# A change to a kernel

A Trainium2 kernel in raw Bass. Each change is traced through the code before it is run; then its result is given, and at the end why.

## The inputs

The reference program's inputs, by name, type and shape:

~~~text
x: float32 [2, 1024, 256]
cond_1024: float32 [2, 256]
L0_attn_Wq: float32 [256, 256]
L0_attn_Wk: float32 [256, 256]
L0_attn_Wv: float32 [256, 256]
L0_attn_conv_q: float32 [256, 4]
L0_attn_conv_k: float32 [256, 4]
L0_attn_conv_v: float32 [256, 4]
L0_attn_Wb: float32 [256, 4]
L0_attn_fir_s: float32 [256, 3]
L0_attn_fir_m: float32 [256, 15]
L0_attn_fir_l: float32 [256, 64]
L0_attn_gW1: float32 [5376, 512]
L0_attn_gb1: float32 [512]
L0_attn_gW2: float32 [512, 20]
L0_attn_gb2: float32 [20]
L0_attn_log_tau: float32 [4]
L0_attn_eps_logit: float32 [4, 5]
L0_attn_norm_w: float32 [64]
L0_attn_Wo: float32 [256, 256]
L0_cond2_W: float32 [256, 512]
L0_cond2_b: float32 [256]
L0_cond2_alpha: float32 [256]
L0_ffn_gate_w: float32 [8, 256]
L0_ffn_gate_b: float32 [8]
L0_ffn_w1: float32 [8, 1024, 256]
L0_ffn_b1: float32 [8, 1024]
L0_ffn_w2: float32 [8, 256, 1024]
L0_ffn_b2: float32 [8, 256]
~~~

## The kernel

This version passes the check below. Parts that the changes do not touch are left out, as marked.

~~~python
from collections import namedtuple
from contextlib import ExitStack
import numpy as np
import concourse.bass as bass
from concourse import mybir
F32 = mybir.dt.float32
ALU = mybir.AluOpType
ACT = mybir.ActivationFunctionType
AX = mybir.AxisListType
P = 128
B, T, D = 2, 1024, 256
C = D // P
J = C * B
H, DV = 4, 64
NP = 5
NS = 4
SUB = 4
# ... lines 18 to 22 left out
CH = 64
CHUNKS = T // CH
HF = 512
E, EH = 8, 1024
N = 512
SEG = 128
BLOCKS = B * T // P + E - 1
# ... lines 30 to 32 left out
def load_and_spike(nc, d, m):
    PARTS = 2
    TU = T // PARTS
    SU = TU * SUB
    UNITS = PARTS * J
    RING = J
    HALF = float(1.5 * 2 ** 23)
    I16 = mybir.dt.int16
    with ExitStack() as own:
        sb = lambda n, s, t=F32: own.enter_context(nc.sbuf_tensor("spike_" + n, s, t))
        sem = lambda n: m.early.enter_context(nc.semaphore("spike_" + n))
# ... lines 44 to 48 left out
        line = [sb(f"line{i}", [P, SUB, TU]) for i in range(2)]
# ... lines 50 to 64 left out
        CHUNKS = W_TILES // W_CHUNK
# ... lines 66 to 74 left out
        w_in = [sem(f"gate_w_in{i}") for i in range(2)]
# ... lines 76 to 257 left out
def project(nc, d, m):
    with ExitStack() as own:
        sb = lambda n, s: own.enter_context(nc.sbuf_tensor("proj_" + n, s, F32))
        sem = lambda n: m.whole.enter_context(nc.semaphore("proj_" + n))
# ... lines 262 to 281 left out
        UNITS = [(i, j) for i in range(3) for j in range(J)]
# ... lines 283 to 285 left out
        TILES = T // P
# ... lines 287 to 337 left out
        def _(act):
# ... lines 339 to 360 left out
            for e in range(2):
                for half in range(2):
                    to = m.beta[e * DV:(e + 1) * DV].rearrange("p (i h) (c b) -> p i h c b", h=2, b=B)
# ... lines 364 to 392 left out
def fir(nc, d, m):
    TILES = B * T // P
# ... lines 395 to 397 left out
    STEP = PER * G
    STEPS = D // STEP
    RING = 3
    S_TAPS = FIR[0]
    with ExitStack() as own:
        sb = lambda n, s: own.enter_context(nc.sbuf_tensor("fir_" + n, s, F32))
        sem = lambda n: m.whole.enter_context(nc.semaphore("fir_" + n))
# ... lines 405 to 408 left out
        v_bank, y_bank, z_bank, s_bank = (
            [own.enter_context(nc.psum_tensor(f"fir_{n}_bank{i}", [P, N], F32)) for i in range(2)] for n in "vyzs")
# ... lines 411 to 418 left out
        LONG_AT = (2, 1)
# ... lines 420 to 444 left out
        def _(pe):
            for i in range(V_BANKS):
                if i >= 2:
                    pe.wait_ge(vt_ready, i - 1)
                for w in range(2 * i, 2 * i + 2):
                    b, t0 = w // CHUNKS, w % CHUNKS * CH
# ... lines 451 to 466 left out
            def turned(n):
# ... lines 468 to 474 left out
            def short_turned(i):
# ... lines 476 to 478 left out
                for a in range(2 * i, 2 * i + 2):
                    b, t0 = divmod(a * P, T)
# ... lines 481 to 510 left out
        def _(dve):
# ... lines 512 to 524 left out
            for n in range(STEPS):
                dve.wait_ge(z_psum, n + 1)
                for f in range(2):
                    for half in range(2):
                        to = m.path[half * CH:(half + 1) * CH, :, LONG_AT[f], n * STEP:(n + 1) * STEP]
# ... lines 530 to 533 left out
def attend(nc, d, m):
    HALF = CHUNKS // 2
    CJ = HALF * J
    BLK = CH // 2
    PER = N // CH
    with ExitStack() as own:
        sb = lambda n, s: own.enter_context(nc.sbuf_tensor("delta_" + n, s, F32))
        sem = lambda n: m.whole.enter_context(nc.semaphore("delta_" + n))
# ... lines 542 to 546 left out
        top = sb("top", [P, CJ, BLK])
# ... lines 548 to 551 left out
        bank = lambda n: own.enter_context(nc.psum_tensor("delta_" + n, [P, N], F32))
# ... lines 553 to 575 left out
        def _(pe):
# ... lines 577 to 639 left out
            def change(n):
# ... lines 641 to 683 left out
        def _(act):
# ... lines 685 to 712 left out
            for n in range(CHUNKS):
# ... lines 714 to 724 left out
                for e in range(2):
                    to = m.path[hd(half), :, NP - 2, :].rearrange("p (b i) (c e v) -> p i e c b v", b=B, c=C, e=2)[:, i, e]
# ... lines 727 to 733 left out
        def _(dve):
            dve.wait_ge(upto_in, 16)
            GROW = 2 * (BLK - 1)
            def fetch(h):
                dve.wait_ge(raw_ready, RAWS * (h + 1))
                if h:
                    dve.wait_ge(inv_scaled, 1)
                for e in range(2):
                    for x in range(2):
                        nc.vector.transpose(below[blk(e, x)].rearrange("p i q -> p i q"),
                                            raw[h][blk(e, x), :, x * BLK:(x + 1) * BLK].rearrange("p n i -> p i n")
                                            ).then_inc(moved, 1)
                nc.vector.transpose(beta[:], m.beta[:, h * HALF:(h + 1) * HALF, :].rearrange("p n j -> p (n j)")
                                    ).then_inc(moved, 1)
                if h:
                    dve.wait_ge(tt_ready, 4)
                    dve.wait_ge(top_ready, 2)
                nc.vector.memset(inv[:], 0.0).then_inc(set_, 1)
                dve.wait_ge(set_, 2 * h + 1)
                nc.vector.memset(inv[:].rearrange("p i c -> p (i c)")[:, ::BLK + 1], 1.0).then_inc(set_, 1)
                dve.wait_ge(moved, 5 * (h + 1))
                nc.vector.tensor_tensor(below[:], below[:], beta[:].unsqueeze(2).broadcast_to([P, BLK, BLK]),
                                        ALU.mult).then_inc(scaled, 1)
                dve.wait_ge(scaled, h + 1)
                dve.wait_ge(set_, 2 * h + 2)
# ... lines 759 to 781 left out
            def local(n):
                dve.wait_ge(l_psum, n + 1)
                nc.vector.tensor_tensor(loc[n % 2][:], l_bank, upto[:].unsqueeze(1).broadcast_to([P, J, CH]),
                                        ALU.mult).then_inc(loc_ready, 1)
# ... lines 786 to 801 left out
def mix(nc, d, m):
    TILES = N // P
    CHUNKS = B * T // N
    PH = NP * H
    with ExitStack() as own:
        sb = lambda n, s: own.enter_context(nc.sbuf_tensor("mix_" + n, s, F32))
        sem = lambda n: m.whole.enter_context(nc.semaphore("mix_" + n))
# ... lines 809 to 816 left out
        b2 = sb("gb2r", [P, PH])
# ... lines 818 to 823 left out
        top = sb("top", [P, TILES * H])
# ... lines 825 to 831 left out
        hid_bank = [own.enter_context(nc.psum_tensor(f"hid_bank{i}", [P, N], F32)) for i in range(2)]
# ... lines 833 to 837 left out
        s = namedtuple("MixSemaphores", names)(*(sem("m_" + n) for n in names))
# ... lines 839 to 843 left out
        def _(sp):
            sp.dma_start(w1h[:], d.gW1[0:D, :].rearrange("(c p) n -> p c n", p=P)).then_inc(s.g_in, 16)
            sp.dma_start(w2[:], d.gW2.rearrange("(f p) n -> p f n", p=P)).then_inc(s.g_in, 16)
            sp.dma_start(wo[:], d.Wo.rearrange("(c p) n -> p c n", p=P)).then_inc(s.g_in, 16)
            for h in range(P // DV):
                sp.dma_start(nw[h * DV:(h + 1) * DV, :], d.norm_w.unsqueeze(1)).then_inc(s.g_in, 16)
            sp.dma_start(b2[:], d.gb2.partition_broadcast(P)).then_inc(s.g_in, 16)
            sp.dma_start(raw[:, 0, 0:H], d.log_tau.partition_broadcast(P)).then_inc(s.g_in, 16)
            sp.dma_start(raw[:, 1, :], d.eps_logit.rearrange("h p -> (h p)").partition_broadcast(P)).then_inc(s.g_in, 16)
            for c in range(C):
                sp.dma_start(m.xT[:, c * B:(c + 1) * B, :], d.xT[c * P:(c + 1) * P]).then_inc(s.x_in, 16)
            sp.wait_ge(s.w1s_scaled, 1)
            sp.dma_start(m.w1s[31:32, :], d.gb1.unsqueeze(0)).then_inc(s.gb1_in, 16)
        @block.gpsimd
        def _(pool):
# ... lines 859 to 863 left out
            def weigh(a):
# ... lines 865 to 868 left out
                nc.gpsimd.tensor_tensor(x, x, w, ALU.mult).then_inc(s.weighted, 1)
# ... lines 870 to 872 left out
        def _(act):
# ... lines 874 to 883 left out
            def gelu(n):
                act.wait_ge(s.st_psum, n + 1)
                nc.scalar.copy(st_t[:], st_bank[:]).then_inc(s.st_ready, 1)
                for f in range(HF // P):
                    act.wait_ge(s.hid_psum, 4 * n + f + 1)
                    nc.scalar.activation(gel[:, f, :], hid_bank[f % 2][:], ACT.Gelu).then_inc(s.gelu_ready, 1)
# ... lines 890 to 899 left out
            def turned_back(a):
                act.wait_ge(s.ot_psum, a + 1)
                k = a % TILES
                nc.scalar.copy(o_t[:, :, k * P:(k + 1) * P],
                               hid_bank[k % 2][:, 0:D].rearrange("p (c t) -> p c t", c=C)).then_inc(s.ot_ready, 1)
# ... lines 905 to 920 left out
        def _(pe):
            def hidden(n):
                b, t0 = where(n)
                pe.wait_ge(s.norm_ready, n + 1)
                pe.wait_ge(s.plain_sums, TILES * (n + 1))
                for k in range(TILES):
                    last = nc.tensor.transpose(st_bank[:, k * P:(k + 1) * P], st[n % 2][:, k, :], m.eye[:])
                last.then_inc(s.st_psum, 1)
                for f in range(HF // P):
                    if n or f >= 2:
                        pe.wait_ge(s.gelu_ready, 4 * n + f - 1)
                    for c in range(C):
                        nc.tensor.matmul(hid_bank[f % 2][:], w1h[:, c, f * P:(f + 1) * P],
                                         m.hs[:, c * B + b, t0:t0 + N], start=(c == 0), stop=False)
                    pe.wait_ge(s.st_ready, n + 1)
                    nc.tensor.matmul(hid_bank[f % 2][:], m.w1s[:, f * P:(f + 1) * P], st_t[:],
                                     start=False, stop=True).then_inc(s.hid_psum, 1)
            def logits(n):
# ... lines 939 to 943 left out
                last.then_inc(s.lg_psum, 1)
# ... lines 945 to 974 left out
        def _(dve):
            dve.wait_ge(s.g_in, LOADS * 16)
            nc.vector.tensor_scalar(m.w1s[0:96, :], m.w1s[0:96, :], 1.0 / DV, None, ALU.mult).then_inc(s.w1s_scaled, 1)
            nc.vector.tensor_scalar(wo[:].rearrange("p c n -> p (c n)"), wo[:].rearrange("p c n -> p (c n)"),
                                    nw[:], None, ALU.mult).then_inc(s.w1s_scaled, 1)
            nc.vector.tensor_scalar(tmp[:, 1, 0:H], raw[:, 0, 0:H], -1.0, None, ALU.mult).then_inc(s.small, 1)
# ... lines 981 to 991 left out
            nc.vector.tensor_copy(by_head(itau[:]), tmp[:, 0, 0:H].unsqueeze(2).broadcast_to([P, H, NP])).then_inc(s.small, 1)
            dve.wait_ge(s.soft_exp, 3)
            nc.vector.tensor_scalar(eps[:], tmp[:, 3, :], 0.2, None, ALU.mult).then_inc(s.small, 1)
            dve.wait_ge(s.small, 7)
            nc.vector.tensor_reduce(tmp[:, 1, 0:H], by_head(eps[:]), AX.X, ALU.add).then_inc(s.small, 1)
            dve.wait_ge(s.small, 8)
            nc.vector.tensor_scalar(tmp[:, 2, 0:H], tmp[:, 1, 0:H], -1.0, 1.0, ALU.mult, ALU.add).then_inc(s.small, 1)
            dve.wait_ge(s.small, 9)
            nc.vector.tensor_copy(by_head(keep[:]), tmp[:, 2, 0:H].unsqueeze(2).broadcast_to([P, H, NP])).then_inc(s.small, 1)
            dve.wait_ge(s.small, 10)
            dve.wait_ge(s.st_set, 4)
            dve.wait_ge(s.x_in, C * 16)
# ... lines 1004 to 1014 left out
            def scores(n):
# ... lines 1016 to 1018 left out
                dve.wait_ge(s.lg_psum, n + 1)
                nc.vector.tensor_tensor(rows(lg), st_bank[:, 0:TILES * PH].rearrange("p (t n) -> p t n", t=TILES),
                                        each(b2), ALU.add).then_inc(s.soft, 1)
                dve.wait_ge(s.soft, SOFT * n + 1)
                nc.vector.tensor_tensor(rows(lg), rows(lg), each(itau), ALU.mult).then_inc(s.soft, 1)
                dve.wait_ge(s.soft, SOFT * n + 2)
                nc.vector.tensor_reduce(top[:], flat, AX.X, ALU.max).then_inc(s.soft, 1)
                dve.wait_ge(s.soft, SOFT * n + 3)
                nc.vector.tensor_tensor(flat, flat, top[:].unsqueeze(2).broadcast_to([P, TILES * H, NP]),
                                        ALU.subtract).then_inc(s.shifted, 1)
            def probs(n):
# ... lines 1030 to 1033 left out
                nc.vector.tensor_reduce(top[:], flat(lg), AX.X, ALU.add).then_inc(s.soft, 1)
                dve.wait_ge(s.soft, SOFT * n + 4)
                nc.vector.reciprocal(top[:], top[:]).then_inc(s.soft, 1)
                dve.wait_ge(s.soft, SOFT * n + 5)
                nc.vector.tensor_tensor(flat(lg), flat(lg), top[:].unsqueeze(2).broadcast_to([P, TILES * H, NP]),
                                        ALU.mult).then_inc(s.soft, 1)
                dve.wait_ge(s.soft, SOFT * n + 6)
                nc.vector.tensor_tensor(rows(lg), rows(lg), each(keep), ALU.mult).then_inc(s.shifted, 1)
# ... lines 1042 to 1050 left out
            def squares(n):
                dve.wait_ge(s.mixed, TILES * (n + 1))
                nc.vector.tensor_tensor(o2[:], o[:], o[:], ALU.mult).then_inc(s.squared, 1)
# ... lines 1054 to 1056 left out
            def normed(n):
# ... lines 1058 to 1061 left out
                nc.vector.tensor_tensor(x, x, rs[:].unsqueeze(2).broadcast_to([P, TILES * H, DV]),
                                        ALU.mult).then_inc(s.on_ready, 1)
            def residual(n):
                b, t0 = where(n)
# ... lines 1066 to 1084 left out
def recur(nc, d, m):
    SWEEPS, TOL = 8, 4e-6
    HALVES = T // N
    UNITS = B * HALVES * C
    ALL = SWEEPS * UNITS
    with ExitStack() as own:
        sb = lambda n, s: own.enter_context(nc.sbuf_tensor("recur_" + n, s, F32))
        sem = lambda n: m.whole.enter_context(nc.semaphore("recur_" + n))
        wg = sb("wg", [P, 2 * C, D])
# ... lines 1094 to 1099 left out
        other = sb("h_other", [P, J, 1 + T])
        step = sb("step", [P, UNITS, N])
        rest = sb("rest", [P, UNITS, N])
        change = sb("change", [P, UNITS, N])
        worst = sb("worst", [P, UNITS])
        fine = sb("fine", [P, UNITS])
# ... lines 1106 to 1115 stand in the diff
        state = (m.h, other)
        RING = 4
        a_bank = bank[:RING]
        j_bank = bank[RING:]
        LAG_F, LAG_R, LAG_SCAN, LAG_ADD = 1, 1, 2, 3
        def unit(u):
            bn, c = divmod(u % UNITS, C)
            b, n = divmod(bn, HALVES)
            return b, n * N, c
        def before(u):
            b, t0, c = unit(u)
            return state[u // UNITS % 2][:, c * B + b, t0:t0 + N]
        def at(u):
            b, t0, c = unit(u)
            return state[u // UNITS % 2][:, c * B + b, 1 + t0:1 + t0 + N]
        def after(u):
            b, t0, c = unit(u)
            return state[(u // UNITS + 1) % 2][:, c * B + b, 1 + t0:1 + t0 + N]
        block = own.enter_context(nc.Block())
        @block.sync
        def _(sp):
            sp.dma_start(wg[:], d.wgT.rearrange("(k p) n -> p k n", p=P)).then_inc(s.w_in, 16)
# ... lines 1138 to 1161 stand in the diff
                if u >= RING:
                    pe.wait_ge(s.f_ready, u - RING + 1)
                nc.tensor.matmul(out, m.eye[:], zw[:, c * B + b, t0:t0 + N], start=True, stop=False)
                pe.wait_ge(s.h_ready, u - u % C + C)
                for k in range(C):
                    last = nc.tensor.matmul(out, wg[:, k, c * P:(c + 1) * P],
                                            state[u // UNITS % 2][:, k * B + b, t0:t0 + N], start=False,
                                            stop=(k == C - 1))
                last.then_inc(s.a_psum, 1)
            pe.wait_ge(s.fine_ready, 1)
            nc.tensor.matmul(bank[0][:, 0:UNITS], m.ones[:], fine[:], start=True, stop=True).then_inc(s.fine_psum, 1)
            pe.wait_ge(s.verdict, 3)
            apart = pe.value_load(found_int[0:1, 0:1], min_val=0, max_val=1)
            with pe.If(apart > 0):
                with pe.Fori(0, T) as t:
                    pe.wait_ge(s.seq_h, t + 1)
                    for c in range(C):
                        for k in range(C):
                            last = nc.tensor.matmul(bank[0][:, c * B:(c + 1) * B], wg[:, k, c * P:(c + 1) * P],
                                                    m.h[:, k * B:(k + 1) * B, bass.ds(t, 1)].rearrange("p b o -> p (b o)"),
# ... lines 1182 to 1185 left out
        def _(act):
            act.wait_ge(s.w_in, W_IN)
            for u in range(UNITS):
                b, t0, c = unit(u)
                j = c * B + b
                nc.scalar.activation(m.h[:, j, 1 + t0:1 + t0 + N], m.xT[:, j, t0:t0 + N], ACT.Tanh,
                                     scale=0.5).then_inc(s.h_ready, 1)
            for u in range(UNITS):
                b, t0, c = unit(u)
# ... lines 1195 to 1201 stand in the diff
                nc.scalar.activation(a_bank[u % RING][:], a_bank[u % RING][:], ACT.Sigmoid).then_inc(s.g_ready, 1)
            def value(u):
                act.wait_ge(s.u_ready, u + 1)
                nc.scalar.activation(step[:, u % UNITS, :], a_bank[u % RING][:], ACT.Tanh).then_inc(s.f_ready, 1)
            def slope(u):
                c = u % C
# ... lines 1208 to 1211 left out
                nc.scalar.activation(out, step[:, u % UNITS, :], ACT.Square).then_inc(s.sq_ready, 1)
# ... lines 1213 to 1222 left out
            apart = act.value_load(found_int[0:1, 0:1], min_val=0, max_val=1)
            with act.If(apart > 0):
                with act.Fori(0, T) as t:
# ... lines 1226 to 1228 left out
                    nc.scalar.activation(m.h[:, :, bass.ds(t + 1, 1)].rearrange("p j o -> p (j o)"), one[:, 2, :],
# ... lines 1230 to 1232 left out
        def _(pool):
            pool.wait_ge(s.h_ready, UNITS)
            def residual(u):
                pool.wait_ge(s.f_ready, u + 1)
                nc.gpsimd.tensor_tensor(rest[:, u % UNITS, :], step[:, u % UNITS, :], at(u),
                                        ALU.subtract).then_inc(s.res_ready, 1)
            def move(u):
                pool.wait_ge(s.change_ready, u + 1)
                nc.gpsimd.tensor_tensor(after(u), at(u), change[:, u % UNITS, :], ALU.add).then_inc(s.h_ready, 1)
            for u in range(ALL + LAG_ADD):
                if LAG_R <= u < ALL + LAG_R:
                    residual(u - LAG_R)
                if u >= LAG_ADD:
# ... lines 1246 to 1262 stand in the diff
                dve.wait_ge(s.g_ready, u + 1)
                nc.vector.tensor_tensor(x, x, m.xT[:, c * B + b, t0:t0 + N], ALU.mult).then_inc(s.gz_ready, 1)
                dve.wait_ge(s.gz_ready, u + 1)
                nc.vector.scalar_tensor_tensor(x, before(u), leak[:, c:c + 1], x, ALU.mult, ALU.add).then_inc(s.u_ready, 1)
            def solve(u):
                b, t0, c = unit(u)
                r = u % UNITS
                first = 0.0 if t0 == 0 else change[:, r - C, N - 1:N]
                dve.wait_ge(s.j_ready, u + 1)
                dve.wait_ge(s.res_ready, u + 1)
                if t0:
                    dve.wait_ge(s.change_ready, u - C + 1)
                nc.vector.tensor_tensor_scan(change[:, r, :], j_bank[u % RING][:], rest[:, r, :], first,
                                             ALU.mult, ALU.add).then_inc(s.change_ready, 1)
# ... lines 1277 to 1288 left out
            nc.vector.tensor_reduce(found[:, 0:1], bank[0][:, 0:UNITS], AX.X, ALU.add).then_inc(s.verdict, 1)
# ... lines 1290 to 1294 left out
            dve.wait_ge(s.h_ready, UNITS + ALL)
            apart = dve.value_load(found_int[0:1, 0:1], min_val=0, max_val=1)
            with dve.If(apart > 0):
                nc.vector.tensor_copy(one[:, 0, :], m.h[:, :, 0]).then_inc(s.seq_h, 1)
                at_t = lambda x, t: x[:, :, bass.ds(t, 1)].rearrange("p j o -> p (j o)")
                with dve.Fori(0, T) as t:
                    dve.wait_ge(s.seq_h, t + 1)
                    nc.vector.tensor_tensor(one[:, 2, :], at_t(m.h, t), leak_j[:], ALU.mult).then_inc(s.seq_hl, 1)
                    dve.wait_ge(s.seq_psum, t + 1)
                    nc.vector.tensor_tensor(one[:, 0, :], bank[0][:, 0:J], at_t(zw, t), ALU.add).then_inc(s.seq_a, 1)
                    dve.wait_ge(s.seq_g, t + 1)
                    nc.vector.tensor_tensor(one[:, 1, :], one[:, 1, :], at_t(m.xT, t), ALU.mult).then_inc(s.seq_u, 1)
# ... lines 1307 to 1310 left out
def experts(nc, d, m, out):
    TOK = B * T
    TILES = TOK // P
    K2 = EH // P
    with ExitStack() as own:
        sb = lambda n, s: own.enter_context(nc.sbuf_tensor("moe_" + n, s, F32))
        sem = lambda n: m.whole.enter_context(nc.semaphore("moe_" + n))
        I32 = mybir.dt.int32
        w2 = sb("w2", [P, E, K2, D])
        b1 = sb("b1", [P, E, K2])
        b2 = sb("b2", [P, E, D])
        gw = sb("gw", [P, C, E])
        gb = sb("gb", [P, E])
        order = sb("order", [P, E])
# ... lines 1325 to 1330 stand in the diff
        total = sb("total", [P, TILES, E])
        cum = sb("cum", [P, TILES + 1, E])
        more = sb("more", [P, E, TILES])
        nblk = sb("nblk", [P, E])
# ... lines 1335 to 1363 stand in the diff
            b, t0 = divmod(a * P, T)
            off = x.shape[2] - T
            return x[:, c * B + b, off + t0:off + t0 + P]
        @block.sync
# ... lines 1368 to 1409 stand in the diff
            for a in range(TILES):
                for c in range(C):
                    last = nc.tensor.matmul(y_bank[:, a * E:(a + 1) * E], tokens(m.h, a, c), gw[:, c, :],
                                            start=(c == 0), stop=(c == C - 1))
            last.then_inc(s.lg_psum, 1)
            def turn(a):
                if a >= 2:
                    pe.wait_ge(s.row_ready, a - 1)
                for c in range(C):
                    last = nc.tensor.transpose(tr_bank[a % 2][:, c * P:(c + 1) * P], tokens(m.h, a, c), m.eye[:])
                last.then_inc(s.turned, 1)
            for a in range(RING):
                turn(a)
            pe.wait_ge(s.r, 4)
            flat = hot[:].rearrange("p a e -> p (a e)")
            nc.tensor.matmul(hid_bank[0][:, 0:TILES * E], before[:], flat, start=True, stop=True)
# ... lines 1426 to 1448 stand in the diff
                last.then_inc(s.y_psum, 1)
            def turn_hidden(g):
                for n in range(2):
                    pe.wait_ge(s.hid_ready, g * 2 + (n + 1))
                    for k in range(K2 // 2):
                        kk = n * (K2 // 2) + k
# ... lines 1455 to 1488 stand in the diff
                act.wait_ge(s.turned, a + 1)
# ... lines 1490 to 1507 stand in the diff
            nc.vector.tensor_tensor(lg[:], y_bank[:, 0:TILES * E].rearrange("p (a e) -> p a e", e=E), wide(gb),
                                    ALU.add).then_inc(s.r, 1)
            dve.wait_ge(s.r, 1)
            nc.vector.tensor_reduce(top[:], lg[:], AX.X, ALU.max).then_inc(s.r, 1)
            dve.wait_ge(s.r, 2)
            nc.vector.tensor_tensor(lg[:], lg[:], top[:].unsqueeze(2).broadcast_to([P, TILES, E]),
                                    ALU.is_equal).then_inc(s.r, 1)
            dve.wait_ge(s.r, 3)
            nc.vector.tensor_tensor(lg[:], lg[:], wide(order), ALU.mult).then_inc(s.picked, 1)
            dve.wait_ge(s.picked, 1)
            nc.vector.tensor_reduce(top[:], lg[:], AX.X, ALU.max).then_inc(s.picked, 1)
            dve.wait_ge(s.picked, 2)
            nc.vector.tensor_tensor(hot[:], lg[:], top[:].unsqueeze(2).broadcast_to([P, TILES, E]),
                                    ALU.is_equal).then_inc(s.r, 1)
            dve.wait_ge(s.count_psum, 1)
            nc.vector.tensor_copy(total[:], hid_bank[1][:, 0:TILES * E].rearrange("p (a e) -> p a e", e=E)).then_inc(s.r, 1)
# ... lines 1524 to 1529 left out
            nc.vector.tensor_tensor(more[:], cum[:, TILES, :].unsqueeze(2).broadcast_to([P, E, TILES]),
                                    edges[:].unsqueeze(1).broadcast_to([P, E, TILES]), ALU.is_gt).then_inc(s.r, 1)
            dve.wait_ge(s.r, n + 1)
            nc.vector.tensor_reduce(nblk[:], more[:], AX.X, ALU.add).then_inc(s.r, 1)
# ... lines 1534 to 1539 left out
            nc.vector.scalar_tensor_tensor(place[:], wide(first), float(P), cum[:, 0:TILES, :], ALU.mult,
                                           ALU.add).then_inc(s.r, 1)
            dve.wait_ge(s.r, n + 1)
            nc.vector.tensor_tensor(place[:], place[:], hid_bank[0][:, 0:TILES * E].rearrange("p (a e) -> p a e", e=E),
                                    ALU.add).then_inc(s.r, 1)
            dve.wait_ge(s.r, n + 2)
            nc.vector.tensor_tensor(place[:], place[:], hot[:], ALU.mult).then_inc(s.r, 1)
# ... lines 1547 to 1595 stand in the diff
    row, col = i[:, None], i[None, :]
    upto = -(row[:, 0:1] % CH <= col[0:1, 0:CH]).astype(np.float32)
    pick = np.zeros((P, 2 * P), np.float32)
    pick[0:DV, P] = 1
    pick[DV:P, P + 32] = 1
    spread = np.zeros((48, 4 * C * B, P), np.float32)
    for g in range(4 * C * B):
        spread[g, g, 0:DV] = 1
        spread[32 + g, g, DV:P] = 1
    return {"c_eye": eye, "c_pick": pick, "c_spread": spread, "c_upto": upto,
# ... lines 1606 to 1611 stand in the diff
    at = np.arange(P)[:, None] - CH - np.arange(CH)[None, :] + k - 1
    inside = (at >= 0) & (at < k)
    return np.where(inside, taps[:, np.clip(at, 0, k - 1)], np.float32(0)).transpose(1, 0, 2)
def layer_kernel(nc, ins, out):
    d = namedtuple("Inputs", ins)(**ins)
    with ExitStack() as ctx:
        def sb(name, shape, life=ctx):
            return life.enter_context(nc.sbuf_tensor(name, shape, F32))
# ... lines 1620 to 1622 left out
        m.eye = sb("eye", [P, P])
# ... lines 1624 to 1627 left out
        m.xT = sb("xT", [P, J, T])
        consts_in = ctx.enter_context(nc.semaphore("consts_in"))
        with ExitStack() as attn:
            m.w1s = sb("w1s", [P, HF], attn)
            m.hs = sb("hs", [P, J, T], attn)
            with nc.Block() as block:
                @block.sync
                def _(sp):
                    sp.dma_start(m.eye[:], d.c_eye).then_inc(consts_in, 16)
# ... lines 1637 to 1644 left out
            m.path = sb("path", [P, B * T // P, NP, D], attn)
# ... lines 1646 to 1648 left out
                m.k = sb("k", [P, J, T], delta)
                m.beta = sb("beta", [P, CHUNKS, J], delta)
                project(nc, d, m)
                m.early.close()
                fir(nc, d, m)
                attend(nc, d, m)
# ... lines 1655 to 1662 stand in the diff
         "gb2", "log_tau", "eps_logit", "norm_w", "Wo"]
def kernel(**inputs):
    import numpy as _np
    import concourse.bacc as _bacc
    from concourse import mybir as _mybir
    from concourse.bass_utils import run_bass_kernel_spmd as _run
# ... lines 1669 to 1672 left out
    lay["xT"] = a["x"].transpose(2, 0, 1)
# ... lines 1674 to 1680 left out
    lay["b1"] = a["L0_ffn_b1"].reshape(E, EH // P, P).transpose(2, 0, 1)
    lay["w2T"] = a["L0_ffn_w2"].transpose(0, 2, 1)
    lay["b2"] = a["L0_ffn_b2"]
    lay.update(constants())
    nc = _bacc.Bacc("TRN2", target_bir_lowering=False, num_devices=1)
    arrays, ins = {}, {}
    for name, v in lay.items():
        v = _np.ascontiguousarray(v)
        arrays[f"in_{name}"] = v
        ins[name] = nc.dram_tensor(f"in_{name}", v.shape, _mybir.dt.from_np(v.dtype), kind="ExternalInput").ap()
# ... lines 1691 to 1693 left out
~~~

## The check

Each version is built for the chip and then run in the instruction-level simulator with its race detector on. The run must end, and the outputs must be finite and agree with the reference within bounds. A version can fail by a data race, a semaphore race, a deadlock, NaN or inf, wrong values, a read of memory that it has not written, or a refusal by the build. The simulator fills memory that was never written with NaN and refuses most reads of bytes that still belong to an earlier tile. The race detector takes semaphore waits and drains, with what follows from them, as order. Queue order serves between TensorE's matmuls and transposes, except in the row-tile case below; on another engine it does not order a compute instruction's write after an earlier compute instruction's read, whatever the distance. It also counts as data races, when nothing orders them, two engines on one PSUM bank and 32-partition quadrant, reads included; two matmuls from different row tiles of one tiling mode into one bank and quadrant; and two Pool instructions in which different Q7 cores both read or both write the same 16 partitions, the cores being counted from each operand's start partition. A wait on an engine's compute instruction covers its earlier compute instructions. Most reads of SBUF or PSUM bytes last written under another tensor's name are refused, padding included.

## Change 1, to the kernel above

~~~diff
--- before.py
+++ after.py
@@ -1106,10 +1106,9 @@
         found = sb("found5", [P, 2])
         one = sb("one_step", [P, 3, J])
         start = sb("h_start", [P, C, B])
-        zero = sb("zero_row", [P, D])
         found_int = own.enter_context(nc.sbuf_tensor("found5_int", [1, 1], mybir.dt.int32))
         bank = [own.enter_context(nc.psum_tensor(f"r_bank{i}", [P, N], F32)) for i in range(8)]
-        names = ("w_in", "ahead", "leaks", "zw_psum", "zw_ready", "h_ready", "a_psum", "g_ready", "gz_ready",
+        names = ("w_in", "ahead", "turned", "turned_out", "rows_out", "leaks", "zw_psum", "zw_ready", "h_ready", "a_psum", "g_ready", "gz_ready",
                  "u_ready", "f_ready", "sq_ready", "j_ready", "res_ready", "change_ready", "worst_ready",
                  "fine_ready", "fine_psum", "verdict", "seq_h", "seq_psum", "seq_a", "seq_g", "seq_u", "seq_hl")
         s = namedtuple("RecurSemaphores", names)(*(sem(n) for n in names))
@@ -1138,24 +1137,33 @@
             sp.dma_start(bias[:], d.bg).then_inc(s.w_in, 16)
             sp.dma_start(alpha[:], d.alpha).then_inc(s.w_in, 16)
             sp.dma_start(start[:], d.condT.rearrange("(c p) b -> p c b", p=P)).then_inc(s.w_in, 16)
+            for i in range(UNITS):
+                sp.wait_ge(s.turned_out, i + 1)
+                sp.dma_start(m.z_rows[2 * i * P:2 * (i + 1) * P, :].rearrange("(a p) n -> p a n", p=P),
+                             change[:, i, :].rearrange("p (a n) -> p a n", n=D)).then_inc(s.rows_out, 16)
             for e in range(E):
                 sp.dma_start(m.w1[:, e], d.w1T[e].rearrange("(c p) n -> p c n", p=P)).then_inc(s.ahead, 16)
-            sp.wait_ge(s.leaks, 1)
-            sp.dma_start(m.slots_in.rearrange("(k p) n -> p k n", p=P),
-                         zero[:].unsqueeze(1).broadcast_to([P, BLOCKS, D])).then_inc(s.ahead, 16)
-            sp.wait_ge(s.ahead, 16 * (E + 1))
+            sp.wait_ge(s.ahead, 16 * E)
         W_IN = 16 * 4
         @block.tensor
         def _(pe):
+            for i in range(UNITS):
+                for a in range(2 * i, 2 * i + 2):
+                    b, t0 = divmod(a * P, T)
+                    for c in range(C):
+                        at_c = a % 2 * D + c * P
+                        last = nc.tensor.transpose(bank[i][:, at_c:at_c + P], m.xT[:, c * B + b, t0:t0 + P], m.eye[:])
+                last.then_inc(s.turned, 1)
             pe.wait_ge(s.w_in, W_IN)
             for u in range(UNITS):
                 b, t0, c = unit(u)
+                pe.wait_ge(s.turned_out, u + 1)
                 for k in range(C):
                     last = nc.tensor.matmul(bank[u][:], wg[:, C + k, c * P:(c + 1) * P], m.xT[:, k * B + b, t0:t0 + N],
                                             start=(k == 0), stop=(k == C - 1))
                 last.then_inc(s.zw_psum, 1)
             pe.wait_ge(s.zw_ready, UNITS)
-            pe.wait_ge(s.leaks, 6)
+            pe.wait_ge(s.leaks, 5)
             for u in range(ALL):
                 b, t0, c = unit(u)
                 out = a_bank[u % RING][:]
@@ -1195,7 +1203,7 @@
                 act.wait_ge(s.zw_psum, u + 1)
                 nc.scalar.activation(zw[:, c * B + b, t0:t0 + N], bank[u][:], ACT.Identity,
                                      bias=bias[:, c:c + 1]).then_inc(s.zw_ready, 1)
-            act.wait_ge(s.leaks, 3)
+            act.wait_ge(s.leaks, 2)
             act.wait_ge(s.zw_ready, UNITS)
             def sigmoid(u):
                 act.wait_ge(s.a_psum, u + 1)
@@ -1246,17 +1254,20 @@
                     move(u - LAG_ADD)
         @block.vector
         def _(dve):
-            nc.vector.memset(zero[:], 0.0).then_inc(s.leaks, 1)
+            for i in range(UNITS):
+                dve.wait_ge(s.turned, i + 1)
+                nc.vector.tensor_copy(change[:, i, :], bank[i][:]).then_inc(s.turned_out, 1)
             dve.wait_ge(s.w_in, W_IN)
             nc.vector.tensor_scalar(leak[:], alpha[:], -1.0, 1.0, ALU.mult, ALU.add).then_inc(s.leaks, 1)
-            dve.wait_ge(s.leaks, 2)
+            dve.wait_ge(s.leaks, 1)
             nc.vector.tensor_scalar(leak_neg[:], leak[:], -1.0, None, ALU.mult).then_inc(s.leaks, 1)
             nc.vector.tensor_copy(leak_j[:].rearrange("p (c b) -> p c b", b=B),
                                   leak[:].unsqueeze(2).broadcast_to([P, C, B])).then_inc(s.leaks, 1)
             for x in state:
                 nc.vector.tensor_copy(x[:, :, 0], start[:].rearrange("p c b -> p (c b)")).then_inc(s.leaks, 1)
-            dve.wait_ge(s.leaks, 6)
+            dve.wait_ge(s.leaks, 5)
             dve.wait_ge(s.h_ready, UNITS)
+            dve.wait_ge(s.rows_out, 16 * UNITS)
             def argument(u):
                 b, t0, c = unit(u)
                 x = a_bank[u % RING][:]
@@ -1325,6 +1336,9 @@
         before = sb("before", [P, P])
         edges = sb("edges", [P, TILES])
         ids = sb("ids", [P, BLOCKS])
+        starts = sb("starts", [P, BLOCKS + 1])
+        line = sb("line", [P, P])
+        token = sb("token", [P, TILES])
         lg = sb("x_lg", [P, TILES, E])
         top = sb("x_top", [P, TILES])
         hot = sb("hot", [P, TILES, E])
@@ -1335,29 +1349,35 @@
         first = sb("first", [P, E])
         place = sb("place", [P, TILES, E])
         slot = sb("slot", [P, TILES])
-        slot_i = own.enter_context(nc.sbuf_tensor("slot_i", [P, TILES], I32))
+        reached = sb("reached", [P, TILES, BLOCKS + 1])
+        in_block = sb("in_block", [P, TILES, 2, BLOCKS])
+        at_line = sb("at_line", [P, TILES])
+        on_line = sb("on_line", [P, TILES, P])
+        empty = sb("empty", [P, BLOCKS])
+        slot_token = own.enter_context(nc.sbuf_tensor("slot_token", [P, BLOCKS], I32))
         upto = sb("upto", [P, BLOCKS, E])
         eid = sb("eid", [P, BLOCKS])
         eid_i = own.enter_context(nc.sbuf_tensor("eid_i", [1, BLOCKS], I32))
         RING = 4
         row = sb("row", [P, RING, D])
-        xin = sb("xin", [P, D])
+        xin = [sb(f"xin{i}", [P, D]) for i in range(2)]
+        zin = [sb(f"zin{i}", [P, D]) for i in range(2)]
         xt = sb("xt", [P, C, P])
         hid = sb("hid", [P, EH])
         ht = sb("ht", [P, K2, P])
-        y = sb("y", [P, D])
+        y = [sb(f"y{i}", [P, D]) for i in range(2)]
         tr_bank = [own.enter_context(nc.psum_tensor(f"x_tr{i}", [P, N], F32)) for i in range(2)]
         hid_bank = [own.enter_context(nc.psum_tensor(f"x_hid{i}", [P, N], F32)) for i in range(2)]
         x_bank = own.enter_context(nc.psum_tensor("x_x", [P, D], F32))
         y_bank = own.enter_context(nc.psum_tensor("x_y", [P, D], F32))
-        names = ("small_in", "w2_in", "b2_in", "lg_psum", "r", "count_psum", "slots_ready", "eid_ready", "turned",
-                 "row_ready", "picked", "x_psum", "xt_ready", "hid_psum", "hid_ready", "ht_psum", "ht_ready",
-                 "y_psum", "y_ready", "y_out", "z_psum", "sum_ready")
+        names = ("small_in", "w2_in", "b2_in", "cleared", "lg_psum", "r", "count_psum", "slots_ready", "slot_psum",
+                 "tokens_ready", "eid_ready", "turned", "row_ready", "picked", "x_psum", "xt_ready", "hid_psum", "hid_ready",
+                 "ht_psum", "ht_ready", "y_psum", "y_half", "y_ready", "y_out")
         s = namedtuple("ExpertSemaphores", names)(*(sem(n) for n in names))
         row_out = [sem(f"row_out{i}") for i in range(RING)]
-        row_in = [sem(f"row_in{i}") for i in range(RING)]
-        x_in, row_done = sem("x_in"), sem("row_done")
-        SMALL = 7
+        x_in = [sem(f"x_in{i}") for i in range(2)]
+        z_in = [sem(f"z_in{i}") for i in range(2)]
+        SMALL = 10
         out_rows = out.rearrange("b t d -> (b t) d")
         block = own.enter_context(nc.Block())
         def tokens(x, a, c):
@@ -1368,42 +1388,40 @@
         def _(sp):
             sp.dma_start(gw[:], d.gate_wT.rearrange("(c p) e -> p c e", p=P)).then_inc(s.small_in, 16)
             sp.dma_start(gb[:], d.gate_b.partition_broadcast(P)).then_inc(s.small_in, 16)
-            sp.dma_start(order[:], d.c_order).then_inc(s.small_in, 16)
-            sp.dma_start(before[:], d.c_before).then_inc(s.small_in, 16)
-            sp.dma_start(edges[:], d.c_edges).then_inc(s.small_in, 16)
-            sp.dma_start(ids[:], d.c_ids).then_inc(s.small_in, 16)
-            sp.dma_start(b1[:], d.b1).then_inc(s.small_in, 16)
+            for to, x in ((order, d.c_order), (before, d.c_before), (edges, d.c_edges), (ids, d.c_ids),
+                          (starts, d.c_starts), (line, d.c_line), (token, d.c_tokens), (b1, d.b1)):
+                sp.dma_start(to[:], x).then_inc(s.small_in, 16)
             for e in range(E):
                 sp.dma_start(w2[:, e], d.w2T[e].rearrange("(k p) n -> p k n", p=P)).then_inc(s.w2_in, 16)
             sp.dma_start(b2[:], d.b2.rearrange("e n -> (e n)").partition_broadcast(P)).then_inc(s.b2_in, 16)
-            for i in range(RING):
-                sp.wait_ge(row_out[i], 16 * (TILES // RING))
-            sp.dma_start(xin[:], m.slots_in[0:P, :]).then_inc(x_in, 16)
-            with sp.Fori(1, BLOCKS) as g:
-                sp.wait_ge(s.x_psum, g)
-                sp.dma_start(xin[:], m.slots_in[bass.ds(g * P, P), :]).then_inc(x_in, 16)
-            for a in range(TILES):
-                sp.wait_ge(s.sum_ready, a + 1)
-                sp.dma_start(out_rows[a * P:(a + 1) * P, :], row[:, a % RING, :]).then_inc(row_done, 16)
-            sp.wait_ge(row_done, 16 * TILES)
         @block.gpsimd
         def _(pool):
-            pool.wait_ge(s.slots_ready, 1)
-            for a in range(TILES):
-                pool.wait_ge(s.row_ready, a + 1)
-                nc.gpsimd.indirect_dma_start(
-                    out=m.slots_in, out_offset=bass.IndirectOffsetOnAxis(ap=slot_i[:, a:a + 1], axis=0),
-                    in_=row[:, a % RING, :], in_offset=None).then_inc(row_out[a % RING], 16)
-            with pool.Fori(0, BLOCKS) as g:
+            for x in (*xin, *zin):
+                nc.gpsimd.memset(x[:], 0.0).then_inc(s.cleared, 1)
+            pool.wait_ge(s.cleared, 4)
+            pool.wait_ge(s.tokens_ready, 1)
+            for i in range(RING):
+                pool.wait_ge(row_out[i], 16 * (TILES // RING))
+            def fetch(g):
+                slots = bass.IndirectOffsetOnAxis(ap=slot_token[:, g:g + 1], axis=0)
+                if g >= 2:
+                    pool.wait_ge(s.x_psum, g - 1)
+                nc.gpsimd.indirect_dma_start(out=xin[g % 2][:], out_offset=None, in_=m.h_rows, in_offset=slots,
+                                             bounds_check=TOK - 1, oob_is_err=False).then_inc(x_in[g % 2], 16)
+                if g >= 2:
+                    pool.wait_ge(s.y_half, g - 1)
+                nc.gpsimd.indirect_dma_start(out=zin[g % 2][:], out_offset=None, in_=m.z_rows, in_offset=slots,
+                                             bounds_check=TOK - 1, oob_is_err=False).then_inc(z_in[g % 2], 16)
+            fetch(0)
+            fetch(1)
+            for g in range(BLOCKS):
                 pool.wait_ge(s.y_ready, g + 1)
-                nc.gpsimd.dma_start(m.slots_out[bass.ds(g * P, P), :], y[:]).then_inc(s.y_out, 16)
+                slots = bass.IndirectOffsetOnAxis(ap=slot_token[:, g:g + 1], axis=0)
+                nc.gpsimd.indirect_dma_start(out=out_rows, out_offset=slots, in_=y[g % 2][:], in_offset=None,
+                                             bounds_check=TOK - 1, oob_is_err=False).then_inc(s.y_out, 16)
+                if g + 2 < BLOCKS:
+                    fetch(g + 2)
             pool.wait_ge(s.y_out, 16 * BLOCKS)
-            for a in range(TILES):
-                if a >= RING and a % RING == 0:
-                    pool.wait_ge(row_done, 16 * a)
-                nc.gpsimd.indirect_dma_start(
-                    out=row[:, a % RING, :], out_offset=None, in_=m.slots_out,
-                    in_offset=bass.IndirectOffsetOnAxis(ap=slot_i[:, a:a + 1], axis=0)).then_inc(row_in[a % RING], 16)
         @block.tensor
         def _(pe):
             pe.wait_ge(s.small_in, SMALL * 16)
@@ -1426,23 +1444,34 @@
             nc.tensor.matmul(hid_bank[1][:, 0:TILES * E], m.ones[:], flat, start=True, stop=True).then_inc(s.count_psum, 1)
             for a in range(RING, TILES):
                 turn(a)
+            pe.wait_ge(s.slots_ready, 2)
+            for a in range(TILES):
+                last = nc.tensor.matmul(x_bank[:, 0:2 * BLOCKS], on_line[:, a, :],
+                                        in_block[:, a].rearrange("p n g -> p (n g)"), start=(a == 0), stop=(a == TILES - 1))
+            last.then_inc(s.slot_psum, 1)
             pe.wait_ge(s.row_ready, TILES)
             pe.wait_ge(s.eid_ready, 1)
-            pe.wait_ge(s.w2_in, 16 * E)
+            pe.wait_ge(s.tokens_ready, 1)
             def turn_in(g):
-                pe.wait_ge(x_in, g * 16 + 16)
+                pe.wait_ge(x_in[g % 2], (g // 2 + 1) * 16)
+                if g:
+                    pe.wait_ge(s.xt_ready, g)
                 for c in range(C):
-                    last = nc.tensor.transpose(x_bank[:, c * P:(c + 1) * P], xin[:, c * P:(c + 1) * P], m.eye[:])
+                    last = nc.tensor.transpose(x_bank[:, c * P:(c + 1) * P], xin[g % 2][:, c * P:(c + 1) * P], m.eye[:])
                 last.then_inc(s.x_psum, 1)
             def hidden(g, e):
                 pe.wait_ge(s.xt_ready, g + 1)
                 for n in range(EH // N):
+                    if g:
+                        pe.wait_ge(s.hid_ready, 2 * (g - 1) + n + 1)
                     for c in range(C):
                         last = nc.tensor.matmul(hid_bank[n][:], xt[:, c, :], m.w1[:, bass.ds(e, 1), c, n * N:(n + 1) * N].rearrange("p o n -> p (o n)"),
                                                 start=(c == 0), stop=(c == C - 1))
                     last.then_inc(s.hid_psum, 1)
             def output(g, e):
                 pe.wait_ge(s.ht_ready, g * K2 + K2)
+                if g:
+                    pe.wait_ge(s.y_half, g)
                 for k in range(K2):
                     last = nc.tensor.matmul(y_bank[:], ht[:, k, :],
                                             w2[:, bass.ds(e, 1), k, :].rearrange("p o n -> p (o n)"), start=(k == 0), stop=(k == K2 - 1))
@@ -1455,34 +1484,19 @@
                         last = nc.tensor.transpose(tr_bank[n][:, k * P:(k + 1) * P], hid[:, kk * P:(kk + 1) * P], m.eye[:])
                     last.then_inc(s.ht_psum, 1)
             def expert(g):
-                return pe.value_load(eid_i[0:1, bass.ds(g, 1)], min_val=0, max_val=E - 1)
-            LAST = BLOCKS - 1
+                return pe.value_load(eid_i[0:1, g:g + 1], min_val=0, max_val=E - 1)
             turn_in(0)
             hidden(0, expert(0))
             turn_in(1)
             turn_hidden(0)
-            hidden(1, expert(1))
-            turn_in(2)
-            output(0, expert(0))
-            turn_hidden(1)
-            with pe.Fori(2, LAST) as g:
+            pe.wait_ge(s.w2_in, 16 * E)
+            for g in range(1, BLOCKS):
                 hidden(g, expert(g))
-                turn_in(g + 1)
-                pe.wait_ge(s.y_ready, g - 1)
+                if g + 1 < BLOCKS:
+                    turn_in(g + 1)
                 output(g - 1, expert(g - 1))
                 turn_hidden(g)
-            hidden(LAST, expert(LAST))
-            pe.wait_ge(s.y_ready, LAST - 1)
-            output(LAST - 1, expert(LAST - 1))
-            turn_hidden(LAST)
-            pe.wait_ge(s.y_ready, LAST)
-            output(LAST, expert(LAST))
-            for a in range(TILES):
-                if a >= 2:
-                    pe.wait_ge(s.sum_ready, a - 1)
-                for c in range(C):
-                    last = nc.tensor.transpose(hid_bank[a % 2][:, c * P:(c + 1) * P], tokens(m.xT, a, c), m.eye[:])
-                last.then_inc(s.z_psum, 1)
+            output(BLOCKS - 1, expert(BLOCKS - 1))
         @block.scalar
         def _(act):
             for a in range(TILES):
@@ -1490,18 +1504,19 @@
                 if a >= RING:
                     act.wait_ge(row_out[a % RING], 16 * (a // RING))
                 nc.scalar.copy(row[:, a % RING, :], tr_bank[a % 2][:, 0:D]).then_inc(s.row_ready, 1)
+                act.wait_ge(s.row_ready, a + 1)
+                act.dma_start(m.h_rows[a * P:(a + 1) * P, :], row[:, a % RING, :]).then_inc(row_out[a % RING], 16)
             act.wait_ge(s.eid_ready, 1)
-            with act.Fori(0, BLOCKS) as g:
-                e = act.value_load(eid_i[0:1, bass.ds(g, 1)], min_val=0, max_val=E - 1)
+            for g in range(BLOCKS):
+                e = act.value_load(eid_i[0:1, g:g + 1], min_val=0, max_val=E - 1)
+                if g:
+                    act.wait_ge(s.y_psum, g)
                 for k in range(K2):
                     act.wait_ge(s.ht_psum, g * 2 + (k // (K2 // 2) + 1))
                     nc.scalar.activation(ht[:, k, :], tr_bank[k // (K2 // 2)][:, k % (K2 // 2) * P:(k % (K2 // 2) + 1) * P],
                                          ACT.Relu, bias=b1[:, bass.ds(e, 1), k]).then_inc(s.ht_ready, 1)
         @block.vector
         def _(dve):
-            def step(n, ins):
-                ins.then_inc(s.r, 1)
-                dve.wait_ge(s.r, n)
             wide = lambda x: x[:].unsqueeze(1).broadcast_to([P, TILES, E])
             dve.wait_ge(s.small_in, SMALL * 16)
             dve.wait_ge(s.lg_psum, 1)
@@ -1547,49 +1562,67 @@
             dve.wait_ge(s.r, n + 3)
             nc.vector.tensor_reduce(slot[:], place[:], AX.X, ALU.add).then_inc(s.r, 1)
             dve.wait_ge(s.r, n + 4)
-            nc.vector.tensor_copy(slot_i[:], slot[:]).then_inc(s.slots_ready, 1)
+            nc.vector.tensor_tensor(reached[:], slot[:].unsqueeze(2).broadcast_to([P, TILES, BLOCKS + 1]),
+                                    starts[:].unsqueeze(1).broadcast_to([P, TILES, BLOCKS + 1]), ALU.is_ge).then_inc(s.r, 1)
+            dve.wait_ge(s.r, n + 5)
+            nc.vector.tensor_tensor(in_block[:, :, 1, :], reached[:, :, 0:BLOCKS], reached[:, :, 1:],
+                                    ALU.subtract).then_inc(s.r, 1)
+            nc.vector.tensor_reduce(top[:], reached[:], AX.X, ALU.add).then_inc(s.r, 1)
+            dve.wait_ge(s.r, n + 7)
+            nc.vector.scalar_tensor_tensor(at_line[:], top[:], float(-P), slot[:], ALU.mult, ALU.add).then_inc(s.r, 1)
+            nc.vector.tensor_tensor(in_block[:, :, 0, :], in_block[:, :, 1, :],
+                                    token[:].unsqueeze(2).broadcast_to([P, TILES, BLOCKS]), ALU.mult).then_inc(s.slots_ready, 1)
+            dve.wait_ge(s.r, n + 8)
+            nc.vector.tensor_scalar(at_line[:], at_line[:], float(P), None, ALU.add).then_inc(s.r, 1)
+            dve.wait_ge(s.r, n + 9)
+            nc.vector.tensor_tensor(on_line[:], at_line[:].unsqueeze(2).broadcast_to([P, TILES, P]),
+                                    line[:].unsqueeze(1).broadcast_to([P, TILES, P]), ALU.is_equal).then_inc(s.slots_ready, 1)
             nc.vector.tensor_tensor(upto[:], first[:].unsqueeze(1).broadcast_to([P, BLOCKS, E]),
                                     ids[:].unsqueeze(2).broadcast_to([P, BLOCKS, E]), ALU.is_le).then_inc(s.r, 1)
-            dve.wait_ge(s.r, n + 5)
+            dve.wait_ge(s.r, n + 10)
             nc.vector.tensor_reduce(eid[:], upto[:], AX.X, ALU.add).then_inc(s.r, 1)
-            dve.wait_ge(s.r, n + 6)
+            dve.wait_ge(s.r, n + 11)
             nc.vector.tensor_scalar(eid[:], eid[:], -1.0, None, ALU.add).then_inc(s.r, 1)
-            dve.wait_ge(s.r, n + 7)
+            dve.wait_ge(s.r, n + 12)
             nc.vector.tensor_copy(eid_i[:], eid[0:1, :]).then_inc(s.eid_ready, 1)
+            dve.wait_ge(s.slot_psum, 1)
+            nc.vector.tensor_scalar(empty[:], x_bank[:, BLOCKS:2 * BLOCKS], float(-2 * TOK), float(2 * TOK), ALU.mult,
+                                    ALU.add).then_inc(s.r, 1)
+            dve.wait_ge(s.r, n + 13)
+            nc.vector.tensor_tensor(empty[:], empty[:], x_bank[:, 0:BLOCKS], ALU.add).then_inc(s.r, 1)
+            dve.wait_ge(s.r, n + 14)
+            nc.vector.tensor_copy(slot_token[:], empty[:]).then_inc(s.tokens_ready, 1)
             dve.wait_ge(s.eid_ready, 1)
             dve.wait_ge(s.b2_in, 16)
             def x_out(g):
                 dve.wait_ge(s.x_psum, g + 1)
+                if g:
+                    dve.wait_ge(s.hid_psum, 2 * g)
                 nc.vector.tensor_copy(xt[:], x_bank[:].rearrange("p (c t) -> p c t", c=C)).then_inc(s.xt_ready, 1)
             def hid_out(g):
                 for n in range(2):
                     dve.wait_ge(s.hid_psum, g * 2 + (n + 1))
+                    if g:
+                        dve.wait_ge(s.ht_psum, 2 * (g - 1) + n + 1)
                     nc.vector.tensor_copy(hid[:, n * N:(n + 1) * N], hid_bank[n][:]).then_inc(s.hid_ready, 1)
-            def y_out(g, wait_store):
-                e = dve.value_load(eid_i[0:1, bass.ds(g, 1)], min_val=0, max_val=E - 1)
+            def y_out(g):
+                e = dve.value_load(eid_i[0:1, g:g + 1], min_val=0, max_val=E - 1)
                 dve.wait_ge(s.y_psum, g + 1)
-                if wait_store:
-                    dve.wait_ge(s.y_out, g * 16)
-                nc.vector.tensor_tensor(y[:], y_bank[:], b2[:, bass.ds(e, 1), :].rearrange("p o n -> p (o n)"),
+                dve.wait_ge(z_in[g % 2], (g // 2 + 1) * 16)
+                if g >= 2:
+                    dve.wait_ge(s.y_out, (g - 1) * 16)
+                nc.vector.tensor_tensor(y[g % 2][:], y_bank[:], zin[g % 2][:], ALU.add).then_inc(s.y_half, 1)
+                dve.wait_ge(s.y_half, g + 1)
+                nc.vector.tensor_tensor(y[g % 2][:], y[g % 2][:], b2[:, bass.ds(e, 1), :].rearrange("p o n -> p (o n)"),
                                         ALU.add).then_inc(s.y_ready, 1)
             x_out(0)
-            hid_out(0)
-            x_out(1)
-            hid_out(1)
-            x_out(2)
-            y_out(0, False)
-            with dve.Fori(2, BLOCKS - 1) as g:
+            for g in range(BLOCKS):
                 hid_out(g)
-                x_out(g + 1)
-                y_out(g - 1, True)
-            hid_out(BLOCKS - 1)
-            y_out(BLOCKS - 2, True)
-            y_out(BLOCKS - 1, True)
-            for a in range(TILES):
-                dve.wait_ge(s.z_psum, a + 1)
-                dve.wait_ge(row_in[a % RING], 16 * (a // RING + 1))
-                nc.vector.tensor_tensor(row[:, a % RING, :], hid_bank[a % 2][:, 0:D], row[:, a % RING, :],
-                                        ALU.add).then_inc(s.sum_ready, 1)
+                if g + 1 < BLOCKS:
+                    x_out(g + 1)
+                if g:
+                    y_out(g - 1)
+            y_out(BLOCKS - 1)
 def constants():
     eye = np.eye(P, dtype=np.float32)
     i = np.arange(P)
@@ -1606,6 +1639,9 @@
             "c_before": (row < col).astype(np.float32),
             "c_edges": np.tile(P * np.arange(B * T // P, dtype=np.float32), (P, 1)),
             "c_ids": np.tile(np.arange(BLOCKS, dtype=np.float32), (P, 1)),
+            "c_starts": np.tile(P * np.arange(BLOCKS + 1, dtype=np.float32), (P, 1)),
+            "c_line": np.tile(np.arange(P, dtype=np.float32), (P, 1)),
+            "c_tokens": (P * np.arange(B * T // P, dtype=np.float32)[None, :] + np.arange(P)[:, None]).astype(np.float32),
             "c_order": np.tile(np.arange(E, 0, -1, dtype=np.float32), (P, 1))}
 def bands(taps):
     k = taps.shape[1]
@@ -1655,8 +1691,8 @@
             mix(nc, d, m)
         m.h = sb("h", [P, J, 1 + T])
         m.w1 = sb("w1", [P, E, C, EH])
-        m.slots_in = nc.dram_tensor("slots_in", (BLOCKS * P, D), F32).ap()
-        m.slots_out = nc.dram_tensor("slots_out", (BLOCKS * P, D), F32).ap()
+        m.z_rows = nc.dram_tensor("z_rows", (B * T, D), F32).ap()
+        m.h_rows = nc.dram_tensor("h_rows", (B * T, D), F32).ap()
         recur(nc, d, m)
         experts(nc, d, m, out)
 _ATTN = ["Wq", "Wk", "Wv", "conv_q", "conv_k", "conv_v", "Wb", "fir_s", "fir_m", "fir_l", "gW1", "gb1", "gW2",
~~~

### Trace

1. The hunks, in order.
   - recur names: `zero` goes; semaphores `turned`, `turned_out`, `rows_out` come.
   - recur sync and tensor: transposes of `m.xT` into `bank[0..7]`, stores of `change` to `m.z_rows`, the zero fill of `slots_in` removed, `leaks` waits lowered.
   - recur scalar and vector: `leaks` thresholds, copies from `bank[i]` to `change`, a wait on `rows_out`.
   - experts buffers: `starts`, `line`, `token`, `reached`, `in_block`, `at_line`, `on_line`, `empty`, `slot_token`; `xin`, `y` doubled, `zin` a new pair; new semaphores; `SMALL = 10`.
   - experts sync and gpsimd: loads; gathers from `h_rows` and `z_rows`; scatter to `out_rows`.
   - experts tensor, scalar, vector: a slot matmul into `x_bank`, unrolled block loops, new waits, a new `y_out`.
   - constants and DRAM: `c_starts`, `c_line`, `c_tokens`, `z_rows`, `h_rows`.

2. recur, row turning. UNITS = 2*2*2 = 8. For i=0, tiles 0 and 1 fill columns 0..511 of `bank[0]`; i=7 takes tiles 14 and 15 into `bank[7]`. Are the later matmuls into `bank[u]` held off the copy? `pe.wait_ge(s.turned_out, u + 1)` closes it. The stores cover rows 0..2047, 256 each, so `z_rows` is written whole. `change` is overwritten by the scan only after `dve.wait_ge(s.rows_out, 16 * UNITS)`, the full sum of eight DMAs, so no partial count can satisfy it.

3. recur, `leaks`. Increments are now leak 1, leak_neg 2, leak_j 3, two state columns 4 and 5. Scalar's wait of 2 covers leak_neg and PE's 5 covers all. The printed thresholds agree.

4. experts, loads. gw, gb and eight in the tuple loop make 10 DMAs, equal to `SMALL = 10`. `starts` has 24 columns and `line` 128, matching their arrays.

5. experts, the `r` count. After n+4: `reached` n+5, subtract n+6, reduce n+7, `at_line` n+8, its shift n+9, `upto` n+10, `eid` n+11 and n+12, `empty` n+13 and n+14. Every wait matches the increment it needs. `top` becomes block+1, so `at_line` = slot - 128*(block+1) + 128, the line inside the block. `in_block` is one-hot from reached[g] - reached[g+1].

6. Slot matmul. Lhs `on_line[:, a, :]` is [128,128], rhs 46 columns, output `x_bank[:, 0:46]`, inside one bank. An empty slot gets 2*2048 = 4096, above TOK-1 = 2047, and is skipped; a full one gets its token. Each VectorE instruction here has at most one PSUM input. Could `turn_in(0)` overwrite `x_bank` too soon? `pe.wait_ge(s.tokens_ready, 1)` closes it. Skipped rows of `xin` and `zin` hold the memset zeros or older finite rows, ordered by `pool.wait_ge(s.cleared, 4)`.

7. `h_rows`. Scalar copies a tile, waits `row_ready` a+1, then stores it. The ring reuse wait `16 * (a // RING)` has one DMA in flight per semaphore, and Pool waits for 64 on each of four before gathering. Ordered.

8. SBUF in experts, per partition. Life-long printed: m.w1 65536, m.h 16400, xT 16384, eye 512 = 98832. The experts' tensors, w2 65536 included, come to 112044. With a 512-byte `m.ones` assumed, the total is 211388 against about 208 KiB usable (the Trainium skill's SBUF page). Lines 1624 to 1627 are left out, so the last 1,400 bytes or so cannot be settled; a space refusal stays possible only.

9. Pipeline reuse on PE, Vector and Scalar. `hid_bank[n]` waits `hid_ready` 2(g-1)+n+1; `xt` waits `hid_psum` 2g; `hid` waits `ht_psum` 2(g-1)+n+1; `ht` waits `y_psum` g; `y_bank` waits `y_half` g. `tr_bank` in `turn_hidden(g)` follows `output(g - 1)`, which waited for all eight `ht_ready` of block g-1. The data hazards close.

10. Can those waits always advance? Pool issues `fetch(0)` and `fetch(1)`. `fetch(2)` stands in Pool's iteration g=0, after `pool.wait_ge(s.y_ready, g + 1)`, that is y_ready >= 1. That increment comes from the second add of `y_out(0)` on Vector.

11. Vector's program: `x_out(0)`; g=0: `hid_out(0)`, `x_out(1)`; g=1: `hid_out(1)`, `x_out(2)`, then `y_out(0)`. `x_out(2)` starts with `dve.wait_ge(s.x_psum, g + 1)`, so x_psum >= 3. The third increment is from PE's `turn_in(2)`, whose first wait is `pe.wait_ge(x_in[g % 2], (g // 2 + 1) * 16)`: x_in[0] >= 32.

12. x_in[0] receives 16 from `fetch(0)` and its next 16 from `fetch(2)`. So the chain is: Vector at `x_out(2)` waits for PE `turn_in(2)`, which waits for Pool `fetch(2)`, which waits for y_ready 1, which Vector produces only after `x_out(2)`. The cycle is closed.

13. Could PE free it otherwise? At g=1 PE runs `hidden(1)`, then `turn_in(2)`, then `output(0)`; it stops at `turn_in(2)`, so y_psum stays 0 and `y_out(0)` could not complete even if Vector reached it. A second cycle runs through PE alone: `turn_in(2)` needs `fetch(2)`, which needs `y_out(0)`, which needs `output(0)`, which follows `turn_in(2)`. Is there another increment of `x_in[0]`, `y_ready` or `x_psum`? The names are made in this function and the printed bodies of the pool, tensor and vector loops show none. No timing avoids it: the program reaches the cycle at g=1 on every schedule.

14. Further on, `y_out` the semaphore is shared. At `y_out(2)` the wait is y_out >= 16, while store 1 may be in flight, since it needs only y_ready 2. The Trainium skill's DMA page says two DMAs in flight on one semaphore can fill such a count together. Whether that would be a semaphore race here is not settled: store 0 is held behind y_ready 1, which never comes, so it is not reached.

15. Weighing. The deadlock at block 2 is certain and comes before the `y_out` count matters; the space total is an unsettled possibility that would stop the build earlier. The forecast is that Pool waits at y_ready 1, PE at x_in[0] 32 and Vector at x_psum 3, with nothing left to move.

Verdict before the run: it deadlocks (chance of passing: 2 in 100).

### Result

The version deadlocked.

~~~text
DeadlockException: Deadlock detected!
simulate(): machine quiescent with 5 timeline(s) still parked — deadlock:
  Core 0: PE waits for PL, PL waits for DVE, DVE waits for PE.
  The program has branches, so an instruction said to be still to come may never run.
  Core 0: PE is stuck at I-7058 (EventSemaphore, just before kernel.py:1460): moe_x_in0 (Sem109) is 16 and must be >= 32. PL I-6603 (DMACopy, kernel.py:1409) would add 16, but comes 3 instructions after I-6598, where PL is stuck; 10 more instructions would add to it.
  Core 0: PL is stuck at I-6598 (RegisterMove, just before kernel.py:1420): moe_y_ready (Sem115) is 0 and must be >= 1. DVE I-11656 (TensorTensor, kernel.py:1616) would add 1, but comes 8 instructions after I-11641, where DVE is stuck; 22 more instructions would add to it.
  Core 0: DVE is stuck at I-11641 (EventSemaphore, just before kernel.py:1601): moe_x_psum (Sem255) is 2 and must be >= 3. PE I-7060 (Matmult, kernel.py:1460) would add 1, but comes 2 instructions after I-7058, where PE is stuck; 20 more instructions would add to it.
  Core 0: SP is stuck at I-12322 (EventSemaphore, just after kernel.py:1396): barrier_Pool_Activation_PE_DVE_SP_release (Sem97) is 0 and must be >= 1. PL I-12325 (EventSemaphore) would add 4, but comes 133 instructions after I-6598, where PL is stuck.
  Core 0: ACT is stuck at I-9903 (EventSemaphore, just before kernel.py:1516): moe_y_psum (Sem117) is 0 and must be >= 1. PE I-7126 (Matmult, kernel.py:1476) would add 1, but comes 21 instructions after I-7058, where PE is stuck; 22 more instructions would add to it.
~~~

## Trying a fix

Steps 10 to 13 found it: PE at moe_x_in0 16 of 32, PL at moe_y_ready 0 of 1, DVE at moe_x_psum 2 of 3. The xin gather must precede the y_ready wait. Step 14's shared y_out count then becomes reachable and needs each store held behind the last.

~~~diff
--- before.py
+++ after.py
@@ -1403,5 +1403,5 @@
             for i in range(RING):
                 pool.wait_ge(row_out[i], 16 * (TILES // RING))
-            def fetch(g):
+            def fetch_x(g):
                 slots = bass.IndirectOffsetOnAxis(ap=slot_token[:, g:g + 1], axis=0)
                 if g >= 2:
@@ -1409,17 +1409,24 @@
                 nc.gpsimd.indirect_dma_start(out=xin[g % 2][:], out_offset=None, in_=m.h_rows, in_offset=slots,
                                              bounds_check=TOK - 1, oob_is_err=False).then_inc(x_in[g % 2], 16)
+            def fetch_z(g):
+                slots = bass.IndirectOffsetOnAxis(ap=slot_token[:, g:g + 1], axis=0)
                 if g >= 2:
                     pool.wait_ge(s.y_half, g - 1)
                 nc.gpsimd.indirect_dma_start(out=zin[g % 2][:], out_offset=None, in_=m.z_rows, in_offset=slots,
                                              bounds_check=TOK - 1, oob_is_err=False).then_inc(z_in[g % 2], 16)
-            fetch(0)
-            fetch(1)
+            for g in range(2):
+                fetch_x(g)
+                fetch_z(g)
             for g in range(BLOCKS):
+                if g + 2 < BLOCKS:
+                    fetch_x(g + 2)
                 pool.wait_ge(s.y_ready, g + 1)
+                if g:
+                    pool.wait_ge(s.y_out, g * 16)
                 slots = bass.IndirectOffsetOnAxis(ap=slot_token[:, g:g + 1], axis=0)
                 nc.gpsimd.indirect_dma_start(out=out_rows, out_offset=slots, in_=y[g % 2][:], in_offset=None,
                                              bounds_check=TOK - 1, oob_is_err=False).then_inc(s.y_out, 16)
                 if g + 2 < BLOCKS:
-                    fetch(g + 2)
+                    fetch_z(g + 2)
             pool.wait_ge(s.y_out, 16 * BLOCKS)
         @block.tensor
~~~

Pool's gather for block 2 now needs only x_psum 1, so PE reaches turn_in(2) and output(0), and Vector reaches y_out(0). Store g starts after stores 0 to g-1 have landed, so its increments come after those counted by y_out(g + 1). No semaphore or buffer is added. The remaining risk is a fault in the block loop or the scatter that the deadlock hid, since neither had run past block 1. Chance of passing: 80 in 100.

The patched version passed the check.

The run confirms that the deadlock is gone and that the outputs agree; the patched version was not run on a chip. The patch cures the fault. The store wait was not tested alone, so the run does not prove it. It gives up the overlap of successive stores. "must precede" is too strong: moving `turn_in` and `x_out` one block later is another place. "needs each store held" is too: one semaphore per `y` slot would do.

## Why change 1 failed

The deciding rule comes from the code: each engine stops at its wait, and the increment each needs stands later in a stopped queue. Before the change the sync queue loaded `xin` for block g behind `sp.wait_ge(s.x_psum, g)`, while `y_ready` was awaited on Pool and PE, so on the sync queue itself no input load stood behind a wait for an output.

A chip would hang too: the Trainium skill's page on hangs names unsatisfiable semaphore waits as a cause (not run).

The trace in hindsight. Steps 10 to 12 decided it. One slip: step 13 says a second cycle "runs through PE alone", but its own chain passes `fetch(2)` on Pool and `y_out(0)` on Vector.

The result settles step 8's doubt, which rested on left-out lines and an assumed `m.ones`: the program was built and simulated, so space was not refused. Step 14's shared count was not reached in the first run.

To carry over. When a change moves a prefetch onto a queue that also waits for a later stage's output, write out how many blocks ahead each consumer runs, and check that the prefetch for a block is issued before the queue waits for any output that is produced only after that block has been consumed.
